# A change to a kernel

A Trainium2 kernel in raw Bass. Each change is traced through the code before it is run; then its result is given, and at the end why.

## The kernel

This version passes the check below. Parts that the changes do not touch are left out, as marked.

~~~python
from contextlib import ExitStack
import numpy as np
import concourse.bass as bass
from concourse import mybir
F32 = mybir.dt.float32
BF16 = mybir.dt.bfloat16
F16 = mybir.dt.float16
I32 = mybir.dt.int32
ALU = mybir.AluOpType
ACT = mybir.ActivationFunctionType
AX = mybir.AxisListType
P = 128
B, L, D = 4, 512, 512
C = 256
NT = B * L // P
TB = L // P
KD = D // P
KC = C // P
# ... lines 19 to 29 left out
    def step(self, ins):
        self.did(ins)
        self.settle()
class Chip:
    def __init__(self, nc, ctx):
        self.nc, self.ctx, self.count = nc, ctx, 0
        self.X = self.sb("X", [P, NT, D])
        self.XN = self.sb("XN", [P, NT, D])
        self.ctxT = self.sb("ctxT", [P, KC, B * L])
        self.ident = self.sb("ident", [P, P])
        self.identb = self.sb("identb", [P, P], BF16)
        self.loaded, self.stored = nc.alloc_semaphore("x_loaded"), nc.alloc_semaphore("output_stored")
        self.stores = 0
    def sb(self, name, shape, dt=F32, ctx=None):
        return (ctx or self.ctx).enter_context(self.nc.sbuf_tensor(name, shape, dt))
    def ps(self, name, shape, dt=F32, ctx=None):
        return (ctx or self.ctx).enter_context(self.nc.psum_tensor(name, shape, dt))
# ... lines 47 to 52 left out
def stage_start(chip, x, ctx_dram):
    nc = chip.nc
    X, ctxT, ident = chip.X, chip.ctxT, chip.ident
    with ExitStack() as st:
        cn = chip.sb("ctx_rows", [P, NT, C], F32, st)
# ... lines 58 to 63 left out
        def _(sp):
            sp.dma_start(cn[:], ctx_dram.rearrange("b (t p) c -> p (b t) c", p=P)).then_inc(s_c, 16)
            sp.dma_start(X[:], x.rearrange("b (t p) c -> p (b t) c", p=P)).then_inc(chip.loaded, 16)
        @block.gpsimd
        def _(pool):
            pool.memset(ident[:], 0.0).then_inc(s_one, 1)
            pool.wait_ge(s_one, 1)
            pool.affine_select(out=ident[:], in_=ident[:], compare_op=ALU.not_equal, fill=1.0, base=0,
                               pattern=[[-1, P]], channel_multiplier=1).then_inc(s_id, 1)
        @block.tensor
        def _(pe):
            pe.wait_ge(s_id, 1)
            pe.wait_ge(s_c, 16)
            for k in range(KC):
                for g in range(NT // 4):
# ... lines 79 to 81 left out
                    for j in range(4):
                        m = pe.transpose(pt[:, n % 2, j, :], cn[:, 4 * g + j, k * P:(k + 1) * P], ident[:])
                    m.then_inc(s_t, 1)
        @block.scalar
        def _(act):
            for k in range(KC):
                for g in range(NT // 4):
                    n = k * (NT // 4) + g
                    act.wait_ge(s_t, n + 1)
                    act.copy(ctxT[:, k, g * 4 * P:(g + 1) * 4 * P].rearrange("p (j t) -> p j t", j=4),
                             pt[:, n % 2]).then_inc(s_cp, 1)
        @block.vector
        def _(dve):
            dve.wait_ge(s_id, 1)
            dve.tensor_copy(chip.identb[:], ident[:]).then_inc(s_idb, 1)
class Norm:
    def __init__(self, chip, name, st, eps=1e-5):
        self.chip, self.X, self.XN, self.eps = chip, chip.X, chip.XN, eps
# ... lines 100 to 106 left out
    def moments(self, dve):
        dve.memset(self.epst[:], self.eps).then_inc(self.s_eps, 1)
        dve.wait_ge(self.chip.loaded, 16)
        for t in range(NT):
            dve.bn_stats(self.statistics[:, t, :], self.X[:, t, :]).then_inc(self.s_st, 1)
# ... lines 112 to 114 left out
    def root(self, act):
        act.wait_ge(self.s_eps, 1)
        act.wait_ge(self.s_mv, NT)
        act.activation(self.std[:], self.mv[:, :, 1], ACT.Sqrt, bias=self.epst[:]).then_inc(self.s_std, 1)
# ... lines 119 to 123 left out
        dve.scalar_tensor_tensor(out=self.shift[:], in0=self.mv[:, :, 0], scalar=-1.0, in1=self.rstd[:],
                                 op0=ALU.mult, op1=ALU.mult).then_inc(self.s_sh, 1)
    def even_rows(self, dve):
        for t in range(0, NT, 2):
            dve.tensor_scalar(self.XN[:, t, :], self.X[:, t, :], self.mv[:, t, 0:1], self.rstd[:, t:t + 1],
                              ALU.subtract, ALU.mult).then_inc(self.s_xd, 1)
    def odd_rows(self, act):
        act.wait_ge(self.s_sh, 1)
        for t in range(1, NT, 2):
            act.activation(self.XN[:, t, :], self.X[:, t, :], ACT.Identity, bias=self.shift[:, t:t + 1],
                           scale=self.rstd[:, t:t + 1]).then_inc(self.s_xa, 1)
    def wait(self, eng):
        eng.wait_ge(self.s_xd, NT // 2)
        eng.wait_ge(self.s_xa, NT // 2)
def store_batch(chip, sp, out, b):
    sp.dma_start(out[b].rearrange("(t p) c -> p t c", p=P), chip.X[:, b * TB:(b + 1) * TB, :]
                 ).then_inc(chip.stored, 16)
    chip.stores += 1
def stage_end(chip, out):
    with ExitStack() as st:
        block = st.enter_context(chip.nc.Block())
        @block.sync
        def _(sp):
            for b in range(chip.stores, B):
                store_batch(chip, sp, out, b)
            sp.wait_ge(chip.stored, 16 * B)
# ... lines 150 to 159 stand in the diff
        def sem(n):
            return chip.sem(f"{name}_{n}")
# ... lines 162 to 177 stand in the diff
        s_ld, s_wt, s_wc = sem("loaded"), sem("w_transposed"), sem("w_copied")
        s_a, s_skip, s_pad = sem("a"), sem("skip"), sem("padded")
        s_x, s_xin, s_conv, s_u = sem("x_proj_in"), sem("xin"), sem("conv"), sem("u")
        s_dbl, s_dblc, s_bcd = sem("xdbl"), sem("xdbl_copied"), sem("bc_stored")
        s_relu = sem("relu")
        s_dt, s_ab, s_e, s_ln = sem("dt"), sem("dt_abs"), sem("dt_exp"), sem("dt_ln")
        s_c, s_err, s_log, s_del, s_du = sem("dve_chain"), sem("log_error"), sem("log"), sem("delta"), sem("du")
        s_bc = [sem(f"bc_loaded{i}") for i in range(NS)]
# ... lines 186 to 193 stand in the diff
            sp.dma_start(x_rows, x_w).then_inc(s_ld, 16)
            sp.dma_start(dt_rows, dt_w.rearrange("(e p) c -> p e c", p=P)).then_inc(s_ld, 16)
            sp.dma_start(small[:, :, 0:TAPS], conv_w.rearrange("(e p) c -> p e c", p=P)).then_inc(s_ld, 16)
            for i, v in enumerate((conv_b, dt_b, d_skip)):
                sp.dma_start(small[:, :, TAPS + i:TAPS + i + 1],
                             v.rearrange("(e p o) -> p e o", p=P, o=1), allow_slow_non_contiguous=True).then_inc(s_ld, 16)
            sp.dma_start(a_in[:], a_log.rearrange("(e p) c -> p e c", p=P)).then_inc(s_ld, 16)
            for b in range(B):
# ... lines 202 to 209 stand in the diff
                        [P, 2, L])).then_inc(s_bc[n % NS], 16)
# ... lines 211 to 362 stand in the diff
                pool.wait_ge(s_ln, b + 1)
                pool.wait_ge(s_err, b + 1)
# ... lines 365 to 381 stand in the diff
            dve.memset(xin[:, :, 0:TAPS - 1], 0.0).then_inc(s_pad, 1)
            dve.wait_ge(s_a, 1)
# ... lines 384 to 407 stand in the diff
                ch.step(dve.tensor_scalar(t[:], ex, 1.0, -1.0, ALU.add, ALU.add))
                dve.tensor_tensor(t[:], ex, t[:], ALU.subtract).then_inc(s_err, 1)
# ... lines 410 to 461 stand in the diff
        pt = chip.ps(name + "_pt", [P, 8, BANK], F32, st)
        s_t, s_a, s_d = chip.sem(name + "_t"), chip.sem(name + "_act"), chip.sem(name + "_dve")
        block = st.enter_context(chip.nc.Block())
        width = xnT.shape[1]
        @block.sync
        def _(sp):
            preload(sp)
        @block.tensor
        def _(pe):
            for t in range(NT):
                if t >= 8:
                    pe.wait_ge((s_a, s_d)[t % 2], (t - 8) // 2 + 1)
                for k in range(width):
                    m = pe.transpose(pt[:, t % 8, k * P:(k + 1) * P], XN[:, t, k * P:(k + 1) * P], ident[:])
                m.then_inc(s_t, 1)
        @block.scalar
        def _(act):
            for t in range(0, NT, 2):
                act.wait_ge(s_t, t + 1)
                act.copy(xnT[:, :, t * P:(t + 1) * P],
                         pt[:, t % 8, :].rearrange("p (k t) -> p k t", k=width)).then_inc(s_a, 1)
        @block.vector
        def _(dve):
            for t in range(1, NT, 2):
                dve.wait_ge(s_t, t + 1)
# ... lines 487 to 490 left out
def split_norm_transposed(chip, name, high, low, preload):
    XN, ident = chip.XN, chip.ident
    with ExitStack() as st:
        pt = chip.ps(name + "_pt", [P, 8, BANK], F32, st)
        s_t, s_h, s_l = chip.sem(name + "_t"), chip.sem(name + "_high"), chip.sem(name + "_low")
        norm = Norm(chip, name + "_norm", st)
        block = st.enter_context(chip.nc.Block())
        def at(x, t):
            return x[:, :, t * P:(t + 1) * P]
        def bank(t):
            return pt[:, t % 8, :].rearrange("p (k t) -> p k t", k=KD)
# ... lines 502 to 505 left out
        def _(pe):
            for t in range(NT):
# ... lines 508 to 510 left out
                for k in range(KD):
                    m = pe.transpose(pt[:, t % 8, k * P:(k + 1) * P], XN[:, t, k * P:(k + 1) * P], ident[:])
                m.then_inc(s_t, 1)
        @block.scalar
        def _(act):
            norm.root(act)
            norm.odd_rows(act)
            for t in range(NT):
                act.wait_ge(s_t, t + 1)
                act.activation(at(high, t), bank(t), ACT.Copy, scale=X_UP).then_inc(s_h, 1)
        @block.vector
        def _(dve):
# ... lines 523 to 525 left out
            for t in range(NT):
                dve.wait_ge(s_h, t + 1)
                dve.scalar_tensor_tensor(out=at(low, t), in0=bank(t), scalar=X_UP, in1=at(high, t),
                                         op0=ALU.mult, op1=ALU.subtract).then_inc(s_l, 1)
def stage_ffn4(chip, name, gate_w, gate_s, up_w, up_s, down_w, down_s):
    nc, X, XN, ident = chip.nc, chip.X, chip.XN, chip.ident
    F = gate_w.shape[0]
    G = F // 512
    R = 4
    NM = 3
    BLK = 512 // (gate_s.shape[1])
    NS = 512 // BLK
    SLOTS = 16
    with ExitStack() as st:
        def sb(n, shape, dt=F32):
            return chip.sb(f"{name}_{n}", shape, dt, st)
# ... lines 542 to 544 left out
        pk = [sb(f"packed{m}", [P, R, 256], I32) for m in range(NM)]
        sc = [sb(f"scales{m}", [P, R, NS]) for m in range(NM)]
        s_pk = [sem(f"packed{m}") for m in range(NM)]
        s_V = sem("V")
        def load(sp, g, first=False):
            for m, (w, s) in enumerate(((gate_w, gate_s), (up_w, up_s), (down_w, down_s))):
                at = bass.ds(g * 512, 512), bass.ds(g * 256, 256), bass.ds(g * NS, NS)
                src, ssrc = (w[at[0], :], s[at[0], :]) if m < 2 else (w[:, at[1]], s[:, at[2]])
# ... lines 553 to 557 left out
        code = [sb(f"code{i}", [P, R, 256], I32) for i in range(2)]
        sign = [sb(f"sign{i}", [P, R, 256], I32) for i in range(2)]
        mag = [sb(f"mag{i}", [P, R, 256]) for i in range(2)]
        sgn = [s[:].bitcast(F32) for s in sign]
        sgs = sb("signed_scale", [P, R, 256])
        V = [XN[:, m * R:(m + 1) * R, :] for m in range(NM)]
        WH, WL = ([[sb(f"w{n}{i}_{m}", [P, R, 512], F16) for m in range(2)] for i in range(2)] for n in "hl")
        WD = [sb(f"wdown{i}", [P, R, 512]) for i in range(2)]
        expo, inv = sb("exponent", [P, R, NS], I32), sb("inverse_power", [P, R], I32)
# ... lines 567 to 574 left out
        s_g, s_u, s_gel, s_int, s_dn = sem("gate"), sem("up"), sem("gelu"), sem("inter"), sem("down")
# ... lines 576 to 581 left out
        def dve_decode(dve, g, step):
# ... lines 583 to 592 left out
            elif op == 2:
                dve.wait_ge(s_code, 2 * unit + 2)
                dve.tensor_scalar(sgn[i], sign[i][:], -0.25, 1.0, ALU.mult, ALU.add).then_inc(s_sgn, 1)
            elif op == 3:
                dve.tensor_scalar(mag[i][:], code[i][:], 2.0, -8.0, ALU.mult, ALU.add).then_inc(s_mag, 1)
            elif op == 4:
                dve.wait_ge(s_mag, 3 * unit + 1)
                dve.scalar_tensor_tensor(out=mag[i][:], in0=code[i][:], scalar=-2.0, in1=mag[i][:],
                                         op0=ALU.add, op1=ALU.max).then_inc(s_mag, 1)
# ... lines 602 to 605 left out
        def normed_scales(dve, g, gb, m):
# ... lines 607 to 610 left out
            dve.tensor_reduce(power[:], expo[:].bitcast(F32), AX.X, ALU.max).then_inc(s_pow, 1)
# ... lines 612 to 614 left out
            dve.tensor_scalar(inv[:], power[:].bitcast(I32), -1.0, float((254 + W_UP) << 23), ALU.mult,
                              ALU.add).then_inc(s_pow, 1)
            dve.tensor_scalar(back[gb][:, m, :], power[:], 2.0 ** -W_UP / X_UP, None, ALU.mult).then_inc(s_norm, 1)
            dve.wait_ge(s_pow, n * 4 + 4)
            dve.tensor_tensor(sc[m][:], sc[m][:], inv[:].bitcast(F32).rearrange("p (r o) -> p r o", o=1).broadcast_to(
                [P, R, NS]), ALU.mult).then_inc(s_norm, 1)
# ... lines 621 to 641 left out
        def _(pe):
            pe.sem_inc(s_dn, 2)
# ... lines 644 to 652 left out
            def product(out, gb, m, cols, toks):
                for k in range(KD):
# ... lines 655 to 657 left out
                    last = pe.matmul(out, w[1], xh[:, k, toks], start=False, stop=(k == KD - 1))
                return last
            def group(g, gb, prepare):
                pe.wait_ge(s_wt, g * 12 + 12 + 2)
                pe.wait_ge(s_lo, g * 8 + 8 + 2)
                for q in range(SLOTS):
# ... lines 664 to 672 left out
                    product(ps_u[:], gb, 1, cols, toks).then_inc(s_u, 1)
# ... lines 674 to 685 left out
        def _(act):
            act.sem_inc(s_gel, 1)
            act.sem_inc(s_wt, 2)
            def group(g, gb, prepare):
                for q in range(SLOTS):
# ... lines 691 to 695 left out
                    act.activation(gel[q % 2], ps_g[:], ACT.Gelu_apprx_tanh,
                                   scale=back[gb][:, 0, q % 4:q % 4 + 1]).then_inc(s_gel, 1)
# ... lines 698 to 710 left out
        def _(pool):
            pool.sem_inc(s_V, 2)
            def unit(g, m, nib, first):
# ... lines 714 to 720 left out
                pool.tensor_tensor(v, sg, sc[m][:].rearrange("p r (s o) -> p (r s) o", o=1).broadcast_to(
                    [P, R * NS, BLK // 2]), ALU.mult).then_inc(s_pc, 1)
# ... lines 723 to 737 left out
        def _(dve):
            dve.sem_inc(s_int, 1)
            dve.sem_inc(s_fold, 1)
            dve.sem_inc(s_lo, 2)
            def fold(g, tc):
# ... lines 743 to 746 left out
                dve.tensor_tensor(x, x, ps_acc[:], ALU.add).then_inc(s_fold, 1)
            def group(g, gb, prepare):
                for q in range(SLOTS):
                    n = g * SLOTS + q
                    dve.wait_ge(s_u, n + 1)
# ... lines 752 to 778 left out
def stage_mix(chip, name, wq, bq, wk, bk):
    nc, X, XN, ctxT, ident = chip.nc, chip.X, chip.XN, chip.ctxT, chip.ident
    DH = wq.shape[0]
    with ExitStack() as st:
        def sb(n, shape, dt=F32):
            return chip.sb(f"{name}_{n}", shape, dt, st)
        def sem(n):
            return chip.sem(f"{name}_{n}")
        w_rows, wT, bias = sb("w_rows", [DH, 2, C]), sb("wT", [P, 2, KC, DH]), sb("bias", [DH, 2])
# ... lines 788 to 794 left out
        norm = Norm(chip, name + "_norm", st)
        s_ld, s_w, s_wc = sem("loaded"), sem("wT"), sem("wT_copied")
# ... lines 797 to 801 left out
        def _(sp):
            for i, (w, v) in enumerate(((wq, bq), (wk, bk))):
                sp.dma_start(w_rows[:, i, :], w).then_inc(s_ld, 16)
                sp.dma_start(bias[:, i:i + 1], v.rearrange("(p o) -> p o", o=1)).then_inc(s_ld, 16)
        @block.gpsimd
        def _(pool):
            norm.wait(pool)
# ... lines 809 to 812 left out
        def _(pe):
            pe.sem_inc(s_t, 1)
# ... lines 815 to 820 left out
            pe.wait_ge(s_wc, 1)
            def turn(b, i, src):
# ... lines 823 to 852 left out
        def _(act):
            act.sem_inc(s_tc, 2)
            act.wait_ge(s_w, 1)
            act.copy(wT[:].rearrange("p i k d -> p (i k d)"), ps_t[:, 0, 0:4 * DH]).then_inc(s_wc, 1)
            norm.root(act)
            norm.odd_rows(act)
            with act.Fori(0, B) as b:
                for i in range(2):
                    act.wait_ge(s_qk, b * 2 + i + 1)
                    act.activation(qkT[:, i, :], ps_o[:, i, :], ACT.Identity, bias=bias[:, i:i + 1]).then_inc(s_qc, 1)
# ... lines 863 to 872 left out
        def _(dve):
            dve.sem_inc(s_f, 2)
# ... lines 875 to 877 left out
            with dve.Fori(0, B) as b:
                for r in range(TB):
                    dve.wait_ge(s_e, b * TB + r + 1)
                    dve.tensor_reduce(top[:, r:r + 1], ps_e[:, r, :], AX.X, ALU.max, negate=True).then_inc(s_top, 1)
# ... lines 882 to 886 left out
                for l in range(TB):
                    dve.wait_ge(s_o, b * TB + l + 1)
                    x = X[:, bass.ds(b * TB + l, 1), :].rearrange("p o d -> p (o d)")
                    dve.tensor_tensor(x, x, ps_o[:, l % 2, :], ALU.add).then_inc(s_f, 1)
class Heads:
    def __init__(self, nc, name, hd, k_heads, chunks, causal):
        self.H, self.hd, self.KH, self.chunks, self.causal = 16, hd, k_heads, chunks, causal
        self.U = B * (D // hd) // self.H
        self.VH = k_heads
        self.scale = float(hd) ** -0.5
# ... lines 897 to 902 left out
def attention_core(chip, name, hs, add, out=None):
    nc, X, XN, ident, identb = chip.nc, chip.X, chip.XN, chip.ident, chip.identb
    U, H, hd, KH, NCH, ROWS = hs.U, hs.H, hs.hd, hs.KH, len(hs.chunks), hs.ROWS
# ... lines 906 to 912 left out
    with ExitStack() as st:
        def sb(n, shape, dt=F32):
            return chip.sb(f"{name}_{n}", shape, dt, st)
# ... lines 916 to 930 left out
        ps_v, ps_y = chip.ps(name + "_pv", [P, L], F32, st), chip.ps(name + "_turned", [P, TB, P], F32, st)
# ... lines 932 to 937 left out
        s_yc, s_yt = sem("y_copied"), sem("y_turned")
# ... lines 939 to 954 left out
        def _(sp):
            def load(u):
                i = u % NB
                if u >= NB:
                    sp.wait_ge(s_pv, 2 * H * (u - NB + 1) + 2)
# ... lines 960 to 1000 left out
        def _(pe):
# ... lines 1002 to 1047 left out
            def turn_group(g):
# ... lines 1049 to 1052 left out
                m.then_inc(s_yt, 1)
# ... lines 1054 to 1081 left out
            pe.sem_inc(s_pv, 2)
            pe.sem_inc(s_yt, 1)
# ... lines 1084 to 1100 left out
        def _(act):
            def exp(u, h, pair):
# ... lines 1103 to 1105 left out
                if hs.causal:
                    for j in range(2):
                        q0 = (2 * pair + j) * P
                        last = act.activation(prob[pair][:, j, q0:], ps_s[pair][:, j, q0:], ACT.Exp, scale=hs.scale)
                else:
                    last = act.activation(prob[pair][:], ps_s[pair][:], ACT.Exp, scale=hs.scale)
                last.then_inc(s_exp, 1)
            def copy_group(g):
                act.wait_ge(s_pv, 2 * (g + 1) * G + 2)
                act.wait_ge(s_yt, g + 1)
                act.copy(yT[:], ps_v[:]).then_inc(s_yc, 1)
# ... lines 1117 to 1122 left out
            def copy_max(n):
# ... lines 1124 to 1126 left out
                act.copy(mrow[n % 2][:], ps_m.rearrange("p q t -> p (q t)")).then_inc(s_mc, 1)
# ... lines 1128 to 1190 left out
def rope_tables(chip, name, pos, freq, cosT, sinT, preload):
    nc, ident = chip.nc, chip.ident
# ... lines 1193 to 1196 left out
        def sb(n, shape, dt=F32):
            return chip.sb(f"{name}_{n}", shape, dt, st)
# ... lines 1199 to 1202 left out
        norm = Norm(chip, name + "_norm", st)
        ang, turns = sb("angle", [P, B, L]), sb("turns", [P, B, L])
        ps = chip.ps(name + "_ps", [P, B, L], F32, st)
# ... lines 1206 to 1250 left out
def stage_attention(chip, name, hs, pos, freq, wq, wkv, wout, bout):
    nc, X, XN, ctxT, ident = chip.nc, chip.X, chip.XN, chip.ctxT, chip.ident
    V = hs.hd + 1
    NH = D // hs.hd
    with ExitStack() as st:
        def sb(n, shape, dt=F32, c=st):
            return chip.sb(f"{name}_{n}", shape, dt, c)
        def sem(n):
            return chip.sem(f"{name}_{n}")
        W, wv, s_w = {"q": sb("wq", [P, KD, D]), "k": sb("wk", [P, KC, D])}, sb("wv", [P, KC, D]), sem("w")
# ... lines 1261 to 1274 left out
        ps, ps_r = chip.ps(name + "_ps", [P, 2, 512], F32, st), chip.ps(name + "_swapped", [P, 2, 512], F32, st)
# ... lines 1276 to 1282 left out
        ITEMS = [(w, b, g) for b in range(B) for g in range(KD) for w in "qk"]
# ... lines 1284 to 1391 left out
def out_projection(chip, name, wout, bout):
    nc, X = chip.nc, chip.X
    with ExitStack() as st:
        aT = chip.sb(name + "_aT", [P, KD, B * L], F32, st)
        w, bias = chip.sb(name + "_w", [P, KD, D], F32, st), chip.sb(name + "_bias", [P, D], F32, st)
        s_w = chip.sem(name + "_w")
# ... lines 1398 to 1401 left out
        ps = chip.ps(name + "_ps", [P, 4, 512], F32, st)
# ... lines 1403 to 1425 left out
def stage_routed_attention(chip, name, hs, w_gate, w_qkv, out):
    nc, X, XN, ident = chip.nc, chip.X, chip.XN, chip.ident
    NH, hd = w_gate.shape[0], hs.hd
    V = hd + 1
    with ExitStack() as st:
        def sb(n, shape, dt=F32):
            return chip.sb(f"{name}_{n}", shape, dt, st)
# ... lines 1433 to 1476 left out
        gate = sb("gate", [P, NT, NH])
# ... lines 1478 to 1492 left out
        ITEMS = [(b, g) for b in range(B) for g in range(KD + 1)]
        block = st.enter_context(nc.Block())
        @block.tensor
        def _(pe):
# ... lines 1497 to 1505 left out
            for b in range(B):
                for g in range(KD + 1):
                    n = b * (KD + 1) + g
                    if g < KD:
# ... lines 1510 to 1523 left out
                        if g:
                            turn = t - 1
# ... lines 1526 to 1530 left out
                    else:
                        turn = b * TB + TB - 1
# ... lines 1533 to 1629 left out
        self.chip, self.gains, self.peak, self.NX = chip, gains, peak, peak.shape[1]
# ... lines 1631 to 1658 left out
def ternary_weights(chip, name, mats, wT, wscale, tanh_rule, gains, peak):
# ... lines 1660 to 1662 left out
    with ExitStack() as st:
        def sb(n, shape, dt=F32):
            return chip.sb(f"{name}_{n}", shape, dt, st)
        def sem(n):
            return chip.sem(f"{name}_{n}")
        SLOTS = 5
        W = sb("w", [P, SLOTS, 2048])
        norm = Norm(chip, name + "_norm", st)
# ... lines 1671 to 1677 left out
        ps = chip.ps(name + "_ps", [P, 2, 2 * BANK], BF16, st)
# ... lines 1679 to 1681 left out
        s_ln, s_neg, s_tern, s_t, s_cp = sem("ln"), sem("negative"), sem("ternary"), sem("t"), sem("copied")
# ... lines 1683 to 1799 left out
def quantised_input(chip, name, gains, wscale, m, xqT, gsc):
    nc, XN = chip.nc, chip.XN
    NX = len(xqT)
    with ExitStack() as st:
        def sb(n, shape, dt=F32):
            return chip.sb(f"{name}_{n}", shape, dt, st)
# ... lines 1806 to 1808 left out
        ss, root, rroot = sb("ss", [P, NT]), sb("root", [P, NT]), sb("rroot", [P, NT])
# ... lines 1810 to 1813 left out
        ps = chip.ps(name + "_ps", [P, 4, 2 * BANK], BF16, st)
# ... lines 1815 to 1884 left out
def stage_bitffn(chip, name, mats, gains=None):
    nc, X, XN = chip.nc, chip.X, chip.XN
# ... lines 1887 to 1890 left out
    with ExitStack() as st0:
# ... lines 1892 to 1895 left out
        st = st0.enter_context(ExitStack())
        def sb(n, shape, dt=F32):
            return chip.sb(f"{name}_{n}", shape, dt, st)
# ... lines 1899 to 1918 left out
        s_g, s_u, s_sig, s_h = sem("gate"), sem("up"), sem("act"), sem("h")
        s_hg, s_ss, s_rt, s_c, s_q = sem("h_gained"), sem("squares"), sem("root"), sem("chain"), sem("quantised")
        s_ht, s_hc, s_d, s_f = sem("hT"), sem("hT_copied"), sem("down"), sem("folded")
# ... lines 1922 to 1973 left out
            def gate(t, c, p):
                n = t * NC + c
                act.wait_ge(s_gs, t + 1)
                act.wait_ge(s_g, n + 1)
                act.wait_ge(s_h, n + 1)
                act.activation(sig[c % 2][:], ps_g[:, c % 2, :], ACT.Silu if gains else ACT.Sigmoid,
                               scale=gsel[p][:, 0:1]).then_inc(s_sig, 1)
            def root(t, p):
                if gains:
                    act.wait_ge(s_h, t * NC + NC + 2)
                    act.wait_ge(s_q, t + 1)
                    act.wait_ge(s_ht, t + 1)
                    act.wait_ge(s_ss, t + 1)
                    act.activation(hq[p][:], h[p], ACT.Square, accum_out=sm[p][:, 0:1]).then_inc(s_ss, 1)
                    act.wait_ge(s_ss, t + 2)
                    act.activation(sm[p][:, 1:2], sm[p][:, 0:1], ACT.Sqrt, scale=1.0 / F,
                                   bias=eps[:]).then_inc(s_rt, 1)
# ... lines 1991 to 2114 left out
        chip = Chip(nc, ctx)
# ... lines 2116 to 2196 left out
~~~

## The check

Each version is built for the chip and then run in the instruction-level simulator with its race detector on. The run must end, and the outputs must be finite and agree with the reference within bounds. A version can fail by a data race, a semaphore race, a deadlock, NaN or inf, wrong values, a read of memory that it has not written, or a refusal by the build. The simulator fills memory that was never written with NaN and refuses most reads of bytes that still belong to an earlier tile.

## Change 1, to the kernel above

~~~diff
--- before.py
+++ after.py
@@ -150,10 +150,12 @@
 def stage_mamba(chip, name, bc_dram, in_w, conv_w, conv_b, x_w, dt_w, dt_b, a_log, d_skip):
     nc, X, XN, ctxT, ident = chip.nc, chip.X, chip.XN, chip.ctxT, chip.ident
     EB = in_w.shape[0] // P
+    EH = EB // 2
     R = dt_w.shape[1]
     N = a_log.shape[1]
     TAPS = conv_w.shape[1]
     W = R + 2 * N
+    NU = 2 * N
     with ExitStack() as st:
         def sb(n, shape, dt=F32):
             return chip.sb(f"{name}_{n}", shape, dt, st)
@@ -162,16 +164,18 @@
         in_T, x_T, dt_T = sb("in_T", [P, KC, EB * P]), sb("x_T", [P, EB, W]), sb("dt_T", [R, EB * P])
         small = sb("small", [P, EB, TAPS + 3])
         a_in, a_neg = sb("a_in", [P, EB, N]), sb("a_neg", [P, EB, N])
-        skip = sb("skip", [P, EB, P])
+        skip, taps = sb("skip", [P, EB, P]), sb("taps", [P, EB, TAPS, P])
         xin = sb("xin", [P, EB, TAPS - 1 + L])
-        u, xdbl = sb("u", [P, EB, L]), sb("xdbl", [W, L])
-        delta, du = ([sb(f"{n}{i}", [P, EB, L]) for i in range(2)] for n in ("delta", "du"))
-        dA, dB, H = ([sb(f"{n}{i}", [P, EB, L]) for i in range(2)] for n in ("dA", "dB", "H"))
+        xdbl, positive = sb("xdbl", [W, L]), sb("positive", [P, EB, L])
+        u, delta, du = ([sb(f"{n}{i}", [P, EB, L]) for i in range(2)] for n in ("u", "delta", "du"))
+        dB, H = ([sb(f"{n}{i}", [P, EH, L]) for i in range(2)] for n in ("dB", "H"))
         NS = 4
         BC = [sb(f"BC{i}", [P, 2, L]) for i in range(NS)]
-        in_rows, x_rows, dt_rows = H[0][:, :, 0:C], H[1][0:W, 0, :], dB[0][:, :, 0:R]
+        in_rows = H[0][:].rearrange("p e (h c) -> p (e h) c", c=C)
+        x_rows, dt_rows = H[1][0:W, 0, :], dB[0][:, 0, 0:EB * R].rearrange("p (e r) -> p e r", e=EB)
         norm = Norm(chip, name + "_norm", st)
-        ps_y, ps_w = chip.ps(name + "_y", [P, EB, L], F32, st), chip.ps(name + "_w", [P, EB, L], F32, st)
+        ps_y, ps_w = chip.ps(name + "_y", [P, EH, L], F32, st), chip.ps(name + "_w", [P, 2, L], F32, st)
+        dA = [chip.ps(f"{name}_dA{i}", [P, EH, L], F32, st) for i in range(2)]
         flat = "p e t -> p (e t)"
         def gate(b):
             return XN[:, b * TB:(b + 1) * TB, :]
@@ -186,8 +190,31 @@
         s_dA, s_dB, s_sc, s_hc, s_acc = sem("dA"), sem("dB"), sem("scanned"), sem("hc"), sem("accumulated")
         s_z, s_y0, s_yz, s_yt, s_add = sem("gate"), sem("y_start"), sem("gated"), sem("y_transposed"), sem("added")
         block = st.enter_context(nc.Block())
-        PROJECT, GATED, COPY_IN, CONV, TURN, ADD, SILU = 2, 1, 2, 3, 5, 7, 8
-        XDBL, STEP, COPY_XDBL, EXP, LOG, RELU, ERROR, ADD_ERROR, DELTA = 8, 10, 11, 13, 14, 15, 14, 15, 15
+        GATED, TURN, PROJECT, CONV, XDBL, STEP = 2, 3, 7, 11, 16, 18
+        SILU, EXP, LOG, ERROR, ADD_ERROR, DELTA = 13, 22, 23, 24, 25, 27
+        ITEMS = [("project", 0, e) for e in range(EB)] + [("conv", 0, e) for e in range(EB)]
+        ITEMS += [("xdbl", 0, 0)] + [("step", 0, e) for e in range(EB)]
+        AT = {}
+        for b in range(B):
+            for k in range(NU):
+                here = []
+                if b and TURN <= k < TURN + TB:
+                    here.append(("turn", b - 1, k - TURN))
+                if b + 1 < B:
+                    if PROJECT <= k < PROJECT + EB:
+                        here.append(("project", b + 1, k - PROJECT))
+                    if CONV <= k < CONV + EB:
+                        here.append(("conv", b + 1, k - CONV))
+                    if k == XDBL:
+                        here.append(("xdbl", b + 1, 0))
+                    if STEP <= k < STEP + EB:
+                        here.append(("step", b + 1, k - STEP))
+                AT[b, k] = here
+                ITEMS += here
+        ITEMS += [("turn", B - 1, t) for t in range(TB)]
+        PLACE = {item: n for n, item in enumerate(ITEMS)}
+        def bank(*item):
+            return ps_w[:, PLACE[item] % 2, :]
         @block.sync
         def _(sp):
             sp.dma_start(in_rows, in_w.rearrange("(e p) c -> p e c", p=P)).then_inc(s_ld, 16)
@@ -202,8 +229,8 @@
                 sp.wait_ge(s_dblc, b + 1)
                 sp.dma_start(bc_dram[b], xdbl[R:W, :]).then_inc(s_bcd, 16)
                 sp.wait_ge(s_bcd, 16 * (b + 1))
-                for s in range(N):
-                    n = b * N + s
+                for k in range(NU):
+                    n, s = b * NU + k, k % N
                     if n >= NS:
                         sp.wait_ge(s_hc, n - NS + 1)
                     sp.dma_start(BC[n % NS][:], bc_dram[b].rearrange("(w n) t -> n w t", w=2)[s:s + 1].broadcast_to(
@@ -211,152 +238,162 @@
         @block.tensor
         def _(pe):
             pe.wait_ge(s_ld, 128)
+            for k in range(KC):
+                for e in range(EB):
+                    m = pe.transpose(ps_w[:, k, e * P:(e + 1) * P], in_rows[:, e, k * P:(k + 1) * P], ident[:])
             for e in range(EB):
-                for k in range(KC):
-                    m = pe.transpose(ps_w[:, k, e * P:(e + 1) * P], in_rows[:, e, k * P:(k + 1) * P], ident[:])
-                m = pe.transpose(ps_w[:, 2, e * W:(e + 1) * W], x_rows[:, e * P:(e + 1) * P], ident[0:W, 0:W])
-                m = pe.transpose(ps_w[0:R, 3, e * P:(e + 1) * P], dt_rows[:, e, :], ident[:])
+                m = pe.transpose(ps_y[:, 0, e * W:(e + 1) * W], x_rows[:, e * P:(e + 1) * P], ident[0:W, 0:W])
+                m = pe.transpose(ps_y[0:R, 1, e * P:(e + 1) * P], dt_rows[:, e, :], ident[:])
             m.then_inc(s_wt, 1)
             pe.wait_ge(s_wc, 3)
-            pe.wait_ge(s_skip, EB)
-            def project(b, e):
-                if e == 0 and b:
-                    pe.wait_ge(s_del, b)
-                if e == 0 and b >= 3:
-                    pe.wait_ge(s_add, b - 2)
-                for k in range(KC):
-                    m = pe.matmul(ps_w[:, e, :], in_T[:, k, e * P:(e + 1) * P],
-                                  ctxT[:, k, b * L:(b + 1) * L], start=(k == 0), stop=(k == KC - 1))
-                m.then_inc(s_x, 1)
-            def xdbl_product(b):
-                pe.wait_ge(s_u, b + 1)
-                if b >= 2:
-                    pe.wait_ge(s_add, b - 1)
-                for e in range(EB):
-                    m = pe.matmul(ps_w[0:W, 0, :], x_T[:, e, :], u[:, e, :], start=(e == 0), stop=(e == EB - 1))
-                m.then_inc(s_dbl, 1)
-            def step_product(b):
-                pe.wait_ge(s_dblc, b + 1)
-                for e in range(EB):
-                    m = pe.matmul(ps_w[:, e, :], dt_T[:, e * P:(e + 1) * P], xdbl[0:R, :], start=True, stop=True)
-                m.then_inc(s_dt, 1)
-            def y_start(b):
-                if b:
-                    pe.wait_ge(s_yz, b)
-                for e in range(EB):
-                    m = pe.matmul(ps_y[:, e, :], skip[:, e, :], u[:, e, :], start=True, stop=True)
+            pe.wait_ge(s_skip, EB + EB * TAPS)
+            pe.wait_ge(s_pad, 4)
+            def free_bank(n):
+                if n < 2:
+                    return
+                kind, b, i = ITEMS[n - 2]
+                if kind == "project":
+                    pe.wait_ge(s_xin, b * EB + i + 1)
+                elif kind == "conv":
+                    pe.wait_ge(s_u, b * EB + i + 1)
+                elif kind == "xdbl":
+                    pe.wait_ge(s_dblc, b + 1)
+                elif kind == "step":
+                    pe.wait_ge(s_relu, b * EB + i + 1)
+                else:
+                    pe.wait_ge(s_add, b * TB + i + 1)
+            def work(kind, b, i):
+                out = bank(kind, b, i)
+                free_bank(PLACE[kind, b, i])
+                if kind == "project":
+                    for k in range(KC):
+                        m = pe.matmul(out, in_T[:, k, i * P:(i + 1) * P],
+                                      ctxT[:, k, b * L:(b + 1) * L], start=(k == 0), stop=(k == KC - 1))
+                    m.then_inc(s_x, 1)
+                elif kind == "conv":
+                    pe.wait_ge(s_xin, b * EB + i + 1)
+                    for k in range(TAPS):
+                        m = pe.matmul(out, taps[:, i, k, :], xin[:, i, k:k + L], start=(k == 0), stop=(k == TAPS - 1))
+                    m.then_inc(s_conv, 1)
+                elif kind == "xdbl":
+                    pe.wait_ge(s_u, (b + 1) * EB)
+                    for e in range(EB):
+                        m = pe.matmul(out[0:W], x_T[:, e, :], u[b % 2][:, e, :], start=(e == 0), stop=(e == EB - 1))
+                    m.then_inc(s_dbl, 1)
+                elif kind == "step":
+                    pe.wait_ge(s_dblc, b + 1)
+                    pe.matmul(out, dt_T[:, i * P:(i + 1) * P], xdbl[0:R, :], start=True, stop=True).then_inc(s_dt, 1)
+                else:
+                    pe.wait_ge(s_yz, 2 * (b + 1))
+                    for e in range(EB):
+                        m = pe.transpose(out[:, e * P:(e + 1) * P], gate(b)[:, e, i * P:(i + 1) * P], ident[:])
+                    m.then_inc(s_yt, 1)
+            def y_start(b, h):
+                if 2 * b + h:
+                    pe.wait_ge(s_yz, 2 * b + h)
+                for j in range(EH):
+                    m = pe.matmul(ps_y[:, j, :], skip[:, h * EH + j, :], u[b % 2][:, h * EH + j, :], start=True, stop=True)
                 m.then_inc(s_y0, 1)
-            def turn_y(b):
-                pe.wait_ge(s_yz, b + 1)
-                if b + 2 < B:
-                    pe.wait_ge(s_xin, (b + 3) * EB)
-                for t in range(TB):
-                    for e in range(EB):
-                        m = pe.transpose(ps_w[:, t, e * P:(e + 1) * P], gate(b)[:, e, t * P:(t + 1) * P], ident[:])
-                    m.then_inc(s_yt, 1)
-            for e in range(EB):
-                project(0, e)
-            xdbl_product(0)
-            step_product(0)
+            for item in ITEMS[:3 * EB + 1]:
+                work(*item)
             for b in range(B):
-                if b + 1 < B:
-                    for e in range(PROJECT):
-                        project(b + 1, e)
-                y_start(b)
-                for s in range(N):
-                    if s == TURN and b:
-                        turn_y(b - 1)
-                    if b + 1 < B:
-                        if PROJECT <= s < EB:
-                            project(b + 1, s)
-                        if s == XDBL:
-                            xdbl_product(b + 1)
-                        if s == STEP:
-                            step_product(b + 1)
-                    pe.wait_ge(s_hc, b * N + s + 1)
-                    for e in range(EB):
-                        m = pe.matmul(ps_y[:, e, :], ident[:], H[s % 2][:, e, :], start=False, stop=True,
+                for k in range(NU):
+                    n = b * NU + k
+                    if k % N == 0:
+                        y_start(b, k // N)
+                    for item in AT[b, k]:
+                        work(*item)
+                    pe.wait_ge(s_hc, n + 1)
+                    for j in range(EH):
+                        m = pe.matmul(ps_y[:, j, :], ident[:], H[n % 2][:, j, :], start=False, stop=True,
                                       skip_group_check=True)
                     m.then_inc(s_acc, 1)
-            turn_y(B - 1)
+            for item in ITEMS[-TB:]:
+                work(*item)
         @block.scalar
         def _(act):
             act.wait_ge(s_ld, 128)
             act.activation(a_neg[:], a_in[:], ACT.Exp).then_inc(s_a, 1)
             act.wait_ge(s_wt, 1)
             act.copy(in_T[:], ps_w[:, 0:KC, :]).then_inc(s_wc, 1)
-            act.copy(x_T[:], ps_w[:, 2, 0:EB * W].rearrange("p (e w) -> p e w", e=EB)).then_inc(s_wc, 1)
-            act.copy(dt_T[:], ps_w[0:R, 3, :]).then_inc(s_wc, 1)
+            act.copy(x_T[:], ps_y[:, 0, 0:EB * W].rearrange("p (e w) -> p e w", e=EB)).then_inc(s_wc, 1)
+            act.copy(dt_T[:], ps_y[0:R, 1, :]).then_inc(s_wc, 1)
             act.wait_ge(s_pad, 4)
-            norm.root(act)
             def copy_in(b, e):
                 act.wait_ge(s_x, b * EB + e + 1)
                 if b:
-                    act.wait_ge(s_del, b)
-                act.copy(xin[:, e, TAPS - 1:], ps_w[:, e, :]).then_inc(s_xin, 1)
-            def silus(b):
-                act.wait_ge(s_conv, b + 1)
-                if b:
-                    act.wait_ge(s_du, b)
-                    act.wait_ge(s_y0, b)
-                act.activation(u[:], delta[b % 2][:], ACT.Silu).then_inc(s_u, 1)
+                    act.wait_ge(s_err, b)
+                    act.wait_ge(s_conv, b * EB)
+                act.copy(xin[:, e, TAPS - 1:], bank("project", b, e)).then_inc(s_xin, 1)
+            def silu(b, e):
+                act.wait_ge(s_conv, b * EB + e + 1)
+                if b >= 2:
+                    act.wait_ge(s_du, b - 1)
+                    act.wait_ge(s_y0, 2 * (b - 1))
+                act.activation(u[b % 2][:, e, :], bank("conv", b, e), ACT.Silu,
+                               bias=small[:, e, TAPS:TAPS + 1]).then_inc(s_u, 1)
+            def gates(b):
+                norm.wait(act)
                 for g in (0, 1) if b == 1 else (b,):
-                    if b:
-                        norm.wait(act)
-                        act.activation(gate(g), gate(g), ACT.Silu).then_inc(s_z, 1)
+                    act.activation(gate(g), gate(g), ACT.Silu).then_inc(s_z, 1)
             def copy_xdbl(b):
                 act.wait_ge(s_dbl, b + 1)
                 if b:
                     act.wait_ge(s_bcd, 16 * b)
-                    act.wait_ge(s_dt, b)
-                act.copy(xdbl[:], ps_w[0:W, 0, :]).then_inc(s_dblc, 1)
+                    act.wait_ge(s_dt, b * EB)
+                act.copy(xdbl[:], bank("xdbl", b, 0)[0:W]).then_inc(s_dblc, 1)
+            def step(b, e):
+                act.wait_ge(s_dt, b * EB + e + 1)
+                if b:
+                    act.wait_ge(s_del, b)
+                act.activation(delta[b % 2][:, e, :], bank("step", b, e), ACT.Abs,
+                               bias=small[:, e, TAPS + 1:TAPS + 2]).then_inc(s_ab, 1)
+                act.activation(positive[:, e, :], bank("step", b, e), ACT.Relu,
+                               bias=small[:, e, TAPS + 1:TAPS + 2]).then_inc(s_relu, 1)
             def exp_part(b):
-                act.wait_ge(s_dt, b + 1)
-                act.wait_ge(s_u, b + 1)
-                for e in range(EB):
-                    act.activation(delta[b % 2][:, e, :], ps_w[:, e, :], ACT.Abs,
-                                   bias=small[:, e, TAPS + 1:TAPS + 2]).then_inc(s_ab, 1)
                 act.wait_ge(s_ab, (b + 1) * EB)
+                act.wait_ge(s_conv, (b + 1) * EB)
                 act.activation(xin[:, :, TAPS - 1:], delta[b % 2][:], ACT.Exp, scale=-1.0).then_inc(s_e, 1)
             def log_part(b):
                 act.wait_ge(s_e, b + 1)
                 act.activation(delta[b % 2][:], xin[:, :, TAPS - 1:], ACT.Ln, bias=1.0).then_inc(s_ln, 1)
-            def relu_part(b):
-                act.wait_ge(s_err, b + 1)
-                act.wait_ge(s_ln, b + 1)
-                for e in range(EB):
-                    act.activation(xin[:, e, TAPS - 1:], ps_w[:, e, :], ACT.Relu,
-                                   bias=small[:, e, TAPS + 1:TAPS + 2]).then_inc(s_relu, 1)
             for e in range(EB):
                 copy_in(0, e)
-            silus(0)
+            for e in range(EB):
+                silu(0, e)
             copy_xdbl(0)
+            for e in range(EB):
+                step(0, e)
             exp_part(0)
             log_part(0)
-            relu_part(0)
+            norm.root(act)
             norm.odd_rows(act)
             for b in range(B):
                 act.wait_ge(s_del, b + 1)
-                for s in range(N):
+                for k in range(NU):
                     if b + 1 < B:
-                        if COPY_IN <= s < COPY_IN + EB:
-                            copy_in(b + 1, s - COPY_IN)
-                        if s == SILU:
-                            silus(b + 1)
-                        if s == COPY_XDBL:
+                        if PROJECT <= k < PROJECT + EB:
+                            copy_in(b + 1, k - PROJECT)
+                        if k in (SILU, SILU + 2):
+                            for e in range(k - SILU, k - SILU + 2):
+                                silu(b + 1, e)
+                        if k == SILU + 2:
+                            gates(b + 1)
+                        if k == XDBL:
                             copy_xdbl(b + 1)
-                        if s == EXP:
+                        if STEP <= k < STEP + EB:
+                            step(b + 1, k - STEP)
+                        if k == EXP:
                             exp_part(b + 1)
-                        if s == LOG:
+                        if k == LOG:
                             log_part(b + 1)
-                        if s == RELU:
-                            relu_part(b + 1)
-                    n = b * N + s
+                    n = b * NU + k
                     if n >= 2:
                         act.wait_ge(s_sc, n - 1)
-                    for e in range(EB):
-                        act.activation(dA[s % 2][:, e, 1:], delta[b % 2][:, e, 1:], ACT.Exp,
-                                       scale=a_neg[:, e, s:s + 1]).then_inc(s_dA, 1)
+                    for j in range(EH):
+                        e = k // N * EH + j
+                        act.activation(dA[n % 2][:, j, 1:], delta[b % 2][:, e, 1:], ACT.Exp,
+                                       scale=a_neg[:, e, k % N:k % N + 1]).then_inc(s_dA, 1)
         @block.gpsimd
         def _(pool):
             def add_error(b):
@@ -365,17 +402,17 @@
                 pool.tensor_tensor(delta[b % 2][:], delta[b % 2][:], du[b % 2][:], ALU.add).then_inc(s_log, 1)
             add_error(0)
             for b in range(B):
-                for s in range(N):
+                for k in range(NU):
                     if b + 1 < B:
-                        if s == ADD_ERROR:
+                        if k == ADD_ERROR:
                             add_error(b + 1)
-                    n = b * N + s
+                    n, h = b * NU + k, k // N
                     pool.wait_ge(s_du, b + 1)
                     pool.wait_ge(s_bc[n % NS], 16 * (n // NS + 1))
                     if n >= 2:
-                        pool.wait_ge(s_sc, n - 1)
-                    pool.tensor_tensor(dB[s % 2][:], du[b % 2][:], BC[n % NS][:, 0:1, :].broadcast_to([P, EB, L]),
-                                       ALU.mult).then_inc(s_dB, 1)
+                        pool.wait_ge(s_hc, n - 1)
+                    pool.tensor_tensor(dB[n % 2][:], du[b % 2][:, h * EH:(h + 1) * EH, :],
+                                       BC[n % NS][:, 0:1, :].broadcast_to([P, EH, L]), ALU.mult).then_inc(s_dB, 1)
         @block.vector
         def _(dve):
             ch = Chain(dve, s_c)
@@ -384,24 +421,14 @@
             dve.tensor_scalar(a_neg[:], a_neg[:], -1.0, None, ALU.mult).then_inc(s_pad, 1)
             dve.wait_ge(s_ld, 128)
             for e in range(EB):
+                for k in range(TAPS):
+                    dve.tensor_scalar(taps[:, e, k, :], ident[:], small[:, e, k:k + 1], None, ALU.mult).then_inc(s_skip, 1)
                 dve.tensor_scalar(skip[:, e, :], ident[:], small[:, e, TAPS + 2:TAPS + 3], None,
                                   ALU.mult).then_inc(s_skip, 1)
             for i in range(2):
                 dve.memset(dA[i][:, :, 0:1], 0.0).then_inc(s_pad, 1)
             dve.wait_ge(s_pad, 4)
             norm.moments(dve)
-            def conv(b, e):
-                w, out = small[:, e, :], delta[b % 2][:, e, :]
-                dve.wait_ge(s_xin, b * EB + e + 1)
-                ch.step(dve.tensor_scalar(out, xin[:, e, 0:L], w[:, 0:1], w[:, TAPS:TAPS + 1],
-                                          ALU.mult, ALU.add))
-                for i in range(1, TAPS):
-                    last = dve.scalar_tensor_tensor(out=out, in0=xin[:, e, i:i + L],
-                                                    scalar=w[:, i:i + 1], in1=out,
-                                                    op0=ALU.mult, op1=ALU.add)
-                    ch.step(last)
-                if e == EB - 1:
-                    dve.sem_inc(s_conv, 1)
             def log_error(b):
                 ex, t = xin[:, :, TAPS - 1:], du[b % 2]
                 dve.wait_ge(s_e, b + 1)
@@ -410,52 +437,49 @@
             def softplus(b):
                 dve.wait_ge(s_log, b + 1)
                 dve.wait_ge(s_relu, (b + 1) * EB)
-                dve.tensor_tensor(delta[b % 2][:], delta[b % 2][:], xin[:, :, TAPS - 1:], ALU.add).then_inc(s_del, 1)
+                dve.tensor_tensor(delta[b % 2][:], delta[b % 2][:], positive[:], ALU.add).then_inc(s_del, 1)
                 dve.wait_ge(s_del, b + 1)
-                dve.wait_ge(s_u, b + 1)
-                dve.tensor_tensor(du[b % 2][:], delta[b % 2][:], u[:], ALU.mult).then_inc(s_du, 1)
-            def gated(b):
-                dve.wait_ge(s_acc, (b + 1) * N)
+                dve.wait_ge(s_u, (b + 1) * EB)
+                dve.tensor_tensor(du[b % 2][:], delta[b % 2][:], u[b % 2][:], ALU.mult).then_inc(s_du, 1)
+            def gated(b, h):
+                dve.wait_ge(s_acc, (2 * b + h + 1) * N)
                 dve.wait_ge(s_z, b + 1)
-                dve.tensor_tensor(gate(b), gate(b), ps_y[:], ALU.mult).then_inc(s_yz, 1)
-            def add_y(b):
-                for t in range(TB):
-                    dve.wait_ge(s_yt, b * TB + t + 1)
-                    at = X[:, b * TB + t, :]
-                    last = dve.tensor_tensor(at, at, ps_w[:, t, :], ALU.add)
-                last.then_inc(s_add, 1)
-            for e in range(EB):
-                conv(0, e)
+                at = gate(b)[:, h * EH:(h + 1) * EH, :]
+                dve.tensor_tensor(at, at, ps_y[:], ALU.mult).then_inc(s_yz, 1)
+            def add_y(b, t):
+                dve.wait_ge(s_yt, b * TB + t + 1)
+                at = X[:, b * TB + t, :]
+                dve.tensor_tensor(at, at, bank("turn", b, t), ALU.add).then_inc(s_add, 1)
             log_error(0)
             norm.inverse(dve)
             norm.even_rows(dve)
             softplus(0)
             for b in range(B):
-                for s in range(N):
-                    if b and s == GATED:
-                        gated(b - 1)
-                    if b and s == ADD:
-                        add_y(b - 1)
+                for k in range(NU):
+                    if k % N == GATED and b * 2 + k // N:
+                        before = b * 2 + k // N - 1
+                        gated(before // 2, before % 2)
+                    if b and TURN < k <= TURN + TB:
+                        add_y(b - 1, k - TURN - 1)
                     if b + 1 < B:
-                        if CONV <= s < CONV + EB:
-                            conv(b + 1, s - CONV)
-                        if s == ERROR:
+                        if k == ERROR:
                             log_error(b + 1)
-                        if s == DELTA:
+                        if k == DELTA:
                             softplus(b + 1)
-                    n, i = b * N + s, s % 2
-                    dve.wait_ge(s_dA, (n + 1) * EB)
+                    n = b * NU + k
+                    dve.wait_ge(s_dA, (n + 1) * EH)
                     dve.wait_ge(s_dB, n + 1)
                     if n >= 2:
                         dve.wait_ge(s_acc, n - 1)
-                    dve.tensor_tensor_scan(H[i][:].rearrange(flat), dA[i][:].rearrange(flat),
-                                           dB[i][:].rearrange(flat), 0.0, ALU.mult, ALU.add).then_inc(s_sc, 1)
+                    dve.tensor_tensor_scan(H[n % 2][:].rearrange(flat), dA[n % 2][:].rearrange(flat),
+                                           dB[n % 2][:].rearrange(flat), 0.0, ALU.mult, ALU.add).then_inc(s_sc, 1)
                     dve.wait_ge(s_sc, n + 1)
                     dve.wait_ge(s_bc[n % NS], 16 * (n // NS + 1))
-                    dve.tensor_tensor(H[i][:], H[i][:], BC[n % NS][:, 1:2, :].broadcast_to([P, EB, L]),
+                    dve.tensor_tensor(H[n % 2][:], H[n % 2][:], BC[n % NS][:, 1:2, :].broadcast_to([P, EH, L]),
                                       ALU.mult).then_inc(s_hc, 1)
-            gated(B - 1)
-            add_y(B - 1)
+            gated(B - 1, 1)
+            for t in range(TB):
+                add_y(B - 1, t)
 def transpose_norm(chip, name, xnT, preload=lambda sp: None):
     XN, ident = chip.XN, chip.ident
     with ExitStack() as st:
~~~

### Trace

1. Hunks in order.
 - Sizes: adds `EH = EB // 2` and `NU = 2 * N`, so a batch runs NU units, each covering half of the EB row groups.
 - Buffers: adds `taps`, `positive` and a double `u`. `dB` and `H` shrink to [P, EH, L]. `dA` moves to PSUM. `ps_y` becomes [P, EH, L] and `ps_w` [P, 2, L]. The staging views `in_rows`, `x_rows` and `dt_rows` are reshaped.
 - Schedule: new constants, an `ITEMS` list, and `bank()` alternating the two `ps_w` banks.
 - SP: BC loads run over NU.
 - PE: `free_bank`, `work`, `y_start(b, h)`, with the convolution now done as matmuls.
 - ACT: `silu`, `gates` and `step` by row group, with `dA` written to PSUM.
 - Pool: `dB` by half. DVE: `taps` built, `conv` removed, `gated(b, h)` and `add_y(b, t)`.

2. Sizes. `gate(b)` is [P, TB, 512] with TB = 4 and was multiplied by `ps_y[:]` of [P, EB, L], so EB = 4 and EH = 2. `N = a_log.shape[1]` is not printed as a number. The removed schedule placed `DELTA` at 15 inside `range(N)`, so N is at least 16; its last action on the last unit fits N = 16. The new `DELTA` = 27 fits NU = 32. N = 16 is used below.

3. PSUM space. `ps_y` takes 2 banks, `ps_w` 2, and `dA` 2 × 2, which makes 8 of 8. Whether lines left out hold another bank is not visible in the printed lines. The scan takes `dA` from PSUM and `dB` from SBUF, so there is one PSUM tensor input. The Trainium skill's PSUM page limits a VectorE instruction to one such input, which is kept.

4. Staging. `in_rows` is H[0] [P, 2, 512] viewed as [P, 4, 256], which is the shape the DMA and the transposes use. `dt_rows` has EB * R columns of dB[0] row 0. The setup transposes fill `ps_w` banks 0 and 1 and `ps_y` banks 0 and 1, and `pe.wait_ge(s_wc, 3)` precedes their reuse. `s_skip` gets 4 × (4 + 1) = 20, equal to `EB + EB * TAPS`. `s_pad` gets xin, a_neg and two dA memsets, 4 in all. These counts agree.

5. Rotating buffers at unit n. `dA[n % 2]` is rewritten after `s_sc >= n - 1`, so scan n-2 is done. `dB[n % 2]` is rewritten after `s_hc >= n - 1`, and the product n-2 follows scan n-2. `H[n % 2]` is rewritten after `s_acc >= n - 1`. The two `dA` buffers are in different banks, so ACT writing one while DVE reads the other does not collide. Column 0 of `dA` is zeroed once and ACT writes only `1:`.

6. Could `xin` be overwritten too early? `copy_in(b)` waits `s_err >= b` and `s_conv >= b * EB`. It comes after `act.wait_ge(s_del, ...)` at the batch head, which follows `s_log` and hence `s_ln`. `exp_part` waits for all convolutions of its batch. Ordered.

7. `positive` and `u`. `step(b, e)` waits `s_del >= b`, so softplus(b-1) has read `positive`. `silu` for b >= 2 waits `s_du >= b - 1` and `s_y0 >= 2 * (b - 1)`. The `ps_w` bank of a step item is released by `s_relu`, and Abs stands ahead of Relu in the same strict FIFO. Closed.

8. Item waits, batch 0, early units. PE conv 2 at k=13 needs silu 0, which ACT issues at k=13. ACT's k=13 work needs conv 0 and 1 from PE k=11 and 12, and those depend only on dA up to 11. Conv 3 at PE k=14 needs silu 1, also from ACT k=13. ACT's silus at k=15 need conv 3, which follows hc of unit 13. All of these move forward.

9. Now k=16, where the second half begins and where `XDBL` = 16 also falls. Do the three engines agree on the order?
 - PE at b=0, k=16 runs `if k % N == 0: y_start(b, k // N)` before `for item in AT[b, k]`. In `y_start(0, 1)`, `2 * b + h` is 1, so it does `pe.wait_ge(s_yz, 1)`. Only afterwards does it reach `("xdbl", 1, 0)`, which increments `s_dbl` to 2.
 - The only increment of `s_yz` is in `gated`. `gated(0, 0)` is called where `k % N == GATED and b * 2 + k // N`. At k=2 the second term is 0, so the first call is at k=18, with before = 0.
 - DVE reaches k=18 only after units 16 and 17. Unit 16 does `dve.wait_ge(s_dA, (n + 1) * EH)`, that is s_dA >= 34.
 - ACT at b=0, k=16 runs `if k == XDBL: copy_xdbl(b + 1)` before its two dA activations. That does `act.wait_ge(s_dbl, 2)`. At this point s_dA is 16 × 2 = 32.

10. The circle: ACT waits for s_dbl = 2 from PE. PE waits for s_yz = 1 from DVE. DVE waits for s_dA = 34 from ACT. Could an earlier value satisfy any link? `s_dbl` is 1 from the startup `xdbl` item. `s_yz` is 0, since no printed `sem_inc` on it exists in this stage. `s_dA` stops at 32. Each engine takes its queue in order, so none can skip past its wait.

11. Does each engine really reach its point? PE gets through acc 15 on `s_hc >= 16`, which needs dA 15, issued in ACT iteration 15 after the silus and `gates(1)`. The norm wait inside `gates` depends on `odd_rows` and `even_rows`, both issued before the loops. So all three arrive at k=16 and stop on every schedule.

12. Does the conclusion depend on N? With N above 17, `xdbl` at k=16 would precede the second `y_start` and the circle would vanish. N is left unprinted, but the old and new constants both fit 16 units per half.

13. Remaining places. `turn` at k=3 to 6 follows `gated(b-1, 1)` at DVE k=2, and add_y at k=4 to 7 releases the banks in time: turn 2 at PE k=5 needs add_y(0), which stands at DVE k=4 ahead of scan 4. SP's BC loads run ahead by at most NS = 4, gated by `s_hc`. No further fault there.

14. Weighing. Memory ordering, counts and operand placement hold. The one finding is the three-engine wait at unit 16 of batch 0, which is certain on every schedule when N is 16. The forecast is a deadlock there, before any output is stored.

Verdict before the run: it deadlocks (chance of passing: 6 in 100).

### Result

The version deadlocked.

~~~text
DeadlockException: Deadlock detected!
simulate(): machine quiescent with 14 timeline(s) still parked — deadlock:
  Core 0: DVE waits for ACT, ACT waits for PE, PE waits for DVE.
  The program has branches, so an instruction said to be still to come may never run.
  Core 0: DVE is stuck at I-2532 (EventSemaphore, just before kernel.py:474): m0_dA (Sem137) is 32 and must be >= 34. ACT I-1315 (Activation, kernel.py:395) would add 1, but comes 2 instructions after I-1312, where ACT is stuck; 223 more instructions would add to it.
  Core 0: ACT is stuck at I-1312 (EventSemaphore, just before kernel.py:344): m0_xdbl (Sem120) is 1 and must be >= 2. PE I-608 (Matmult, kernel.py:281) would add 1, but comes 6 instructions after I-601, where PE is stuck; 2 more instructions would add to it.
  Core 0: PE is stuck at I-601 (Matmult, kernel.py:295): m0_gated (Sem144) is 0 and must be >= 1. DVE I-2546 (TensorTensor, kernel.py:448) would add 1, but comes 9 instructions after I-2532, where DVE is stuck; 7 more instructions would add to it.
  Core 0: SP is stuck at I-216 (DMACopy, kernel.py:236): m0_hc (Sem140) is 16 and must be >= 17. DVE I-2536 (TensorTensor, kernel.py:478) would add 1, but comes 3 instructions after I-2532, where DVE is stuck; 111 more instructions would add to it.
  Core 0: PL is stuck at I-1872 (TensorTensor, kernel.py:414): m0_hc (Sem140) is 16 and must be
~~~

## Trying a fix

Steps 9 and 10 found it: DVE stops at m0_dA 32 of 34, ACT at m0_xdbl 1 of 2, PE at m0_gated 0 of 1. At `k` = 16 PE must issue `xdbl` before `y_start(0, 1)`; swapping them cuts the circle and keeps every slot.

~~~diff
--- before.py
+++ after.py
@@ -300,8 +300,8 @@
                 for k in range(NU):
                     n = b * NU + k
+                    for item in AT[b, k]:
+                        work(*item)
                     if k % N == 0:
                         y_start(b, k // N)
-                    for item in AT[b, k]:
-                        work(*item)
                     pe.wait_ge(s_hc, n + 1)
                     for j in range(EH):
~~~

At unit 16 `xdbl` needs only the ACT silus of `k` = 13 and 15, so `s_dbl` reaches 2, ACT issues dA 16 and 17, and DVE reaches `gated(0, 0)` at `k` = 18. `step` at `k` = 18 follows `y_start`, but `gated` stands ahead of scan 18, so that link is tight yet open. Item order, banks and counts stay. The remaining risk is a race or wrong value beyond unit 16, which the deadlock hid. Chance of passing: 85 in 100.

The patched version passed the check.

The run confirms that the swap cures the wait circle, and that no race or wrong value lay behind it; the patched version was not run on a chip. It takes back no part of the change. The swap matters only with XDBL at 16: by the code, a smaller XDBL puts `xdbl` ahead of `y_start(0, 1)` anyway, and at 17 `xdbl` would still stand behind it and the circle would close again. STEP = 18 and GATED = 2 have no margin either: a step item one unit earlier, or `gated` one unit later, would close another circle.

## Why change 1 failed

The rule comes from the code and the message: each engine works through its own instruction stream in order, so a circle of waits among three streams never opens.

In the earlier passing kernel `y_start` stood only at the head of a batch, where ACT itself waited for nothing from PE until `COPY_IN` = 2, after `gated` at s = 1.

A chip would hang too: the debugging page of the Trainium skill names unsatisfiable semaphore waits as a cause of hangs.

The trace in hindsight. The trace's forecast was right, and steps 9 and 10 decided it.

Step 12 is false: "With N above 17, `xdbl` at k=16 would precede the second `y_start` and the circle would vanish". N above 16 already puts `xdbl` first, but at N = 17 to 21 another circle forms: `y_start` stands ahead of a step item (that of k = 18 for N = 17, of k = N for N = 18 to 21), ACT waits there on `s_dt` before the dA of that unit, and DVE needs that dA before `gated` (not run).

Step 1 is wrong on two small points that decide nothing: `x_rows` is not reshaped, it is still `H[1][0:W, 0, :]`, and `gates` works by batch, not by row group.

Step 2 took N = 16 by inference. The message settles it: 32 + 1 + 223 = 256 = 4 * 32 * 2 increments of dA. Step 3's doubt about other PSUM banks is settled by the program having been built and run. The patched version's pass bears out step 13's "No further fault there".

To carry over. When a loop is split so that a wait once at the head of a batch now also falls mid-loop, list what the same engine has queued behind that wait, in this trip and in later ones, and check that the awaited increment needs none of it, directly or through another engine.
